# A change to a kernel

A Trainium2 kernel in raw Bass. Each change is traced through the code before it is run; then its result is given, and at the end why.

## The inputs

From the reference program:

~~~python
kernel_name = 'mk_early_fusion_d1_tok_img768_r4_755968'
~~~

The reference program's inputs, by name, type and shape:

~~~text
x: float32 [32, 64, 64, 3]
txt: float32 [32, 32, 192]
L0_tok_W: float32 [768, 192]
L0_tok_b: float32 [192]
L0_tok_pos_emb: float32 [16, 192]
L0_attn_Wq: float32 [192, 192]
L0_attn_bq: float32 [192]
L0_attn_Wk: float32 [192, 192]
L0_attn_bk: float32 [192]
L0_attn_Wv: float32 [192, 192]
L0_attn_bv: float32 [192]
L0_attn_Wo: float32 [192, 192]
L0_attn_bo: float32 [192]
L0_ffn_gate_w: float32 [8, 192]
L0_ffn_w13: float32 [8, 1024, 192]
L0_ffn_w2: float32 [8, 192, 512]
L0_ffn_norm_w: float32 [8, 192]
~~~

## The kernel

This version passes the check below. Parts that the changes do not touch are left out, as marked.

~~~python
from contextlib import ExitStack
import numpy as np
import concourse.bass as bass
from concourse import mybir
F32 = mybir.dt.float32
BF16 = mybir.dt.bfloat16
U32 = mybir.dt.uint32
ALU = mybir.AluOpType
ACT = mybir.ActivationFunctionType
AX = mybir.AxisListType
P = 128
B, IMG, PATCH, CH = 32, 64, 16, 3
NPATCH = (IMG // PATCH) ** 2
PDIM = PATCH * PATCH * CH
PK = PDIM // P
NTXT = 32
S = NPATCH + NTXT
D = 192
D0, D1 = P, D - P
HEADS, HD = 12, 16
HG = HEADS // 4
NT = B // 2
HALF = 64
N = B * S
E, H = 8, 512
MH = H // P
CAP = -(-5 * 2 * N // (4 * E))
CC, CR = 4, CAP // 4
ROW = D + E + 2
W_COL, ID_COL, RMS_COL = D, D + E, D + E + 1
SPP = E * CAP // P
FAR = 1.0e5
LN_EPS, RMS_EPS = 1e-5, 1e-6
assert CAP == 480 and N == 1536
def shape_constants():
    c = {}
    half = D // 2
# ... lines 38 to 46 left out
        for j, scale in ((0, HD ** -0.5), (1, 1.0)):
# ... lines 48 to 51 left out
    c["mask"] = np.tile(mask, (1, HEADS))
    live = np.zeros(P, bool)
    live[:S] = live[HALF:HALF + S] = True
    experts = np.tile(np.arange(E, dtype=np.float32), (P, 1))
# ... lines 56 to 64 left out
    before = (np.arange(P)[:, None] < np.arange(P)[None, :]) & live[:, None]
# ... lines 66 to 73 left out
SMALL = SPARE0 + SPP
PEEL = 6
STEPS = {"B": 1, "C": 1, "R1": 3, "R2": 8}
def build(nc, patches, txt, posb, tokb, tokw, wqkv, wo, gate, w13, w2, normw,
          rope, mask, small, order, ident, out):
    slots = nc.dram_tensor("slots", (E * CAP, ROW), F32, kind="Internal").ap()
    fused = nc.dram_tensor("patch_tokens", (B * NPATCH, D), F32, kind="Internal").ap()
    with ExitStack() as ctx:
        def sb(name, shape, dt=F32):
            return ctx.enter_context(nc.sbuf_tensor(name, shape, dt))
        def sem(name):
            return ctx.enter_context(nc.semaphore(name))
        ident_sb = sb("ident_sb", [P, P])
        rope_sb = sb("rope_sb", [P, 2, 2 * D])
        mask_sb = sb("mask_sb", [P, HEADS, S])
# ... lines 89 to 98 left out
        wo0_sb = sb("wo0_sb", [P, D])
        wo1_sb = sb("wo1_sb", [D1 + 1, D])
# ... lines 101 to 110 left out
        rc = sb("rc", [P, 2 * D])
        rs = sb("rs", [P, 2 * D])
        qk = sb("qk", [P, 2, HEADS, 32])
# ... lines 114 to 116 left out
        sm = sb("sm", [P, HEADS * S])
        mx = sb("mx", [P, HEADS])
        pr = sb("pr", [P, HEADS, 64])
        pT = sb("pT", [P, 2, HEADS // 2, P])
        rden = sb("rden", [P, HEADS])
        att = sb("att", [P, D])
        oT0 = sb("oT0", [P, P])
        oT1 = sb("oT1", [D1 + 1, P])
# ... lines 125 to 128 left out
        x2 = sb("x2", [P, 2, D])
        rows = sb("rows", [P, 4, ROW])
        x2T0 = sb("x2T0", [P, P])
        x2T1 = sb("x2T1", [D1, P])
        squares = sb("squares", [P, D])
        ssq = sb("ssq", [P, 2])
        ms = sb("ms", [P, 2])
        lg = sb("lg", [P, E])
# ... lines 137 to 141 left out
        count = sb("count", [P, E])
        pos = sb("pos", [P, 2, E])
# ... lines 144 to 147 left out
        gapd = sb("gapd", [P, 2])
        ratio = sb("ratio", [P, 2])
# ... lines 150 to 167 left out
        bank = [ctx.enter_context(nc.psum_tensor(f"bank{i}", [P, 512], F32)) for i in range(8)]
# ... lines 169 to 177 left out
        s_qkv = sem("qkv_product"); s_rope = sem("rope_parts"); s_qk = sem("qk_ready")
        s_v = sem("v_ready"); s_qkt = sem("qk_turned"); s_qkT = sem("qkT_ready")
        sA = sem("vector_step_A")
        s_sc = sem("scores"); s_sh = sem("scores_shifted"); s_exp = sem("exp_ready")
        s_pt = sem("probs_turned"); s_pT = sem("pT_ready"); sB = sem("vector_step_B")
        s_scread = sem("scores_read")
        s_pv = sem("values_product"); s_att = sem("attention_ready"); s_ot = sem("attention_turned")
        s_oT = sem("oT_ready"); s_proj = sem("projection"); s_var2 = sem("variance2_ready")
# ... lines 186 to 188 left out
        s_ms = sem("mean_square"); s_rms = sem("rms_ready"); s_gate = sem("logits")
        s_lg = sem("logits_copied"); s_top = sem("logits_sorted"); s_choice = sem("choice_ready")
        s_chosen = sem("chosen_ready"); s_diff = sem("logit_gap"); s_ratio = sem("ratio_ready")
        s_hots = sem("hots_ready"); s_pos = sem("positions"); s_slot = sem("slot_ready")
        s_disp = sem("slots_written"); sR1 = sem("vector_step_R1")
        sR2 = sem("vector_step_R2"); s_rowx = sem("row_x_ready")
# ... lines 195 to 201 left out
        def pipeline(eng, iteration):
            def stages(i):
                return ([0 <= i - k < NT for k in range(5)]
                        + [i % 2 == 1 and 5 <= i <= NT + 3, i % 2 == 0 and 6 <= i <= NT + 4])
            for i in range(PEEL):
                iteration(i, i // 2, i, i % 4, *stages(i))
            with eng.Fori(PEEL // 4, NT // 4 - 1) as turn:
                for k in range(PEEL, PEEL + 4):
                    iteration(turn * 4 + (k - 4), turn * 2 + (k // 2 - 2), PEEL, k % 4, *stages(k))
            for i in range(NT - 2, NT + 5):
                iteration(i, i // 2, i, i % 4, *stages(i))
        @block.sync
        def _(sp):
# ... lines 215 to 225 left out
            sp.dma_start(rope_sb[:, :, :], rope.rearrange("p (a b) -> p a b", a=2)).then_inc(s_const, 16)
            sp.dma_start(mask_sb[:, :, :], mask.rearrange("p (a b) -> p a b", a=HEADS)).then_inc(s_const, 16)
            sp.dma_start(small_sb[:, :], small).then_inc(s_const, 16)
            sp.dma_start(orderf_sb[:, :], order).then_inc(s_const, 16)
            sp.dma_start(wqkv0_sb[:, :], wqkv[0:P, :]).then_inc(s_wqkv, 16)
            sp.dma_start(wqkv1_sb[:, :], wqkv[P:D + 1, :]).then_inc(s_wqkv, 16)
            sp.dma_start(wo0_sb[:, :], wo[0:P, :]).then_inc(s_wo, 16)
            sp.dma_start(wo1_sb[:, :], wo[P:D + 1, :]).then_inc(s_wo, 16)
            sp.dma_start(gate_sb[:, 0, :], gate[0:P, :]).then_inc(s_wo, 16)
            sp.dma_start(gate_sb[0:D1, 1, :], gate[P:D, :]).then_inc(s_wo, 16)
            sp.wait_ge(s_ptok, 4)
            sp.dma_start(fused.rearrange("(g p) d -> p g d", p=P), ptok_sb[:, :, :]).then_inc(s_ptok_out, 16)
            sp.wait_ge(s_ptok_out, 16)
            fu = fused.rearrange("(t two s) d -> two s t d", two=2, s=NPATCH)
            for two in range(2):
                sp.dma_start(h_all[two * HALF:two * HALF + NPATCH, :, :], fu[two]).then_inc(s_ptok_in, 16)
            sp.wait_ge(s_zero, 1)
            sp.dma_start(out[N:N + CAP, :].rearrange("(c p) d -> p c d", p=CR),
# ... lines 244 to 246 left out
            def load_weights(e, par):
                sp.dma_start(w13a_sb[:, par, :], w13[bass.ds(e * D, P), :]).then_inc(s_w[par], 16)
                sp.dma_start(w13b_sb[:, par, :], w13[bass.ds(e * D + P, D1), :]).then_inc(s_w[par], 16)
                sp.dma_start(w2_sb[:, par, :, :],
                             w2[bass.ds(e * H, H), :].rearrange("(m p) d -> p m d", p=P)).then_inc(s_w[par], 16)
            def load_slots(e, par):
                sp.dma_start(zs[:, par, :, :],
                             slots[bass.ds(e * CAP, CAP), :].rearrange("(c p) r -> p c r", p=CR)).then_inc(s_zs[par], 16)
            load_weights(0, 0)
            load_weights(1, 1)
            sp.wait_ge(s_x2, NT)
            ho = out[0:N, :].rearrange("(b s) d -> b s d", s=S).rearrange("(t two) s d -> two s t d", two=2)
            for two in range(2):
                sp.dma_start(ho[two], h_all[two * HALF:two * HALF + S, :, :]).then_inc(s_h_out, 16)
            sp.wait_ge(s_disp, 32 * NT + 16)
            load_slots(0, 0)
            load_slots(1, 1)
# ... lines 264 to 272 left out
        def _(pe):
            pe.wait_ge(s_tokw, 16)
            pe.wait_ge(s_patch, 32)
            for g in range(4):
                for k in range(PK):
                    mm = pe.matmul(bank[g][:, 0:D], patch_sb[:, k, g * P:(g + 1) * P], tokw_sb[:, k, :],
                                   start=(k == 0), stop=(k == PK - 1))
                mm.then_inc(s_pe_tok, 1)
            pe.wait_ge(s_const, 16 * 5)
            pe.wait_ge(s_wqkv, 32)
# ... lines 283 to 285 left out
            def iteration(i, half, i0, quad, a, b, c, d, m, r1, r2):
                par = quad % 2
                if a:
                    pe.wait_ge(s_xn, i + 1)
                    if i0 >= 1:
                        pe.wait_ge(s_rope, i)
                    pe.transpose(bank[4][:, 0:P], xn[:, 0:D0], ident_sb[:, :])
                    pe.transpose(bank[4][0:D1, P:2 * P], xn[:, D0:D], ident_sb[:, :]).then_inc(s_xt, 1)
                if b:
                    pe.wait_ge(s_qkT, 5 * i)
# ... lines 296 to 298 left out
                    for g in range(HG):
                        for two in range(2):
                            lo = two * HALF
                            mm = pe.matmul(bank[g // 2][lo:lo + HALF, (g % 2) * 4 * S:(g % 2 + 1) * 4 * S],
                                           qT[:, q, g, lo:lo + HALF],
                                           kbd[:, q, two, g, :, :].rearrange("p a b -> p (a b)"),
                                           start=True, stop=True)
                    mm.then_inc(s_sc, 1)
                if c:
                    pe.wait_ge(s_pT, 2 * (i - 1))
# ... lines 309 to 311 left out
                    for p in range(HEADS // 2):
                        for two in range(2):
                            lo = two * HALF
                            w = 2 * (HD + 1)
                            mm = pe.matmul(bank[6][lo:lo + HALF, p * w:(p + 1) * w],
                                           pT[:, par, p, lo:lo + HALF],
                                           vbd[:, par, two, p, :, :].rearrange("p a b -> p (a b)"),
                                           start=True, stop=True)
                    mm.then_inc(s_pv, 1)
                if a:
                    pe.wait_ge(s_xT, i + 1)
                    x0 = xT0[:, :, :, :].rearrange("p a b c -> p (a b c)")
                    x1 = xT1[:, :, :, :].rearrange("p a b c -> p (a b c)")
                    pe.matmul(bank[4][:, 0:2 * D], x0[:, HALF:3 * HALF], wqkv0_sb[:, 0:2 * D], start=True, stop=False)
                    pe.matmul(bank[4][:, 0:2 * D], x1[:, HALF:3 * HALF], wqkv1_sb[:, 0:2 * D], start=False, stop=True)
                    if i0 >= 1:
                        pe.wait_ge(s_v, 4 * i)
                    for two in range(2):
                        o = bank[5][:, two * D:(two + 1) * D]
                        pe.matmul(o, x0[:, two * P:(two + 1) * P], wqkv0_sb[:, 2 * D:3 * D], start=True, stop=False)
                        mm = pe.matmul(o, x1[:, two * P:(two + 1) * P], wqkv1_sb[:, 2 * D:3 * D], start=False, stop=True)
                    mm.then_inc(s_qkv, 1)
                if d:
                    pe.wait_ge(s_x2, i - 2)
                    if i0 >= 4:
                        pe.wait_ge(s_lg, i - 3)
                    if i0 >= 6 and not par:
                        pe.wait_ge(sR2, STEPS["R2"] * (half - 3) + 2)
                    pe.transpose(bank[7][:, 0:P], x2[:, 1 - par, 0:D0], ident_sb[:, :])
                    pe.transpose(bank[7][0:D1, P:2 * P], x2[:, 1 - par, D0:D], ident_sb[:, :]).then_inc(s_x2t, 1)
                if b:
                    pe.wait_ge(s_exp, i)
                    for p in range(HEADS // 2):
                        mm = pe.transpose(bank[p // 3][:, (p % 3) * P:(p % 3 + 1) * P],
                                          pr[:, 2 * p:2 * p + 2, :].rearrange("p a b -> p (a b)"), ident_sb[:, :])
                        if p % 3 == 2:
                            mm.then_inc(s_pt, 1)
                if c:
                    pe.wait_ge(s_att, i - 1)
                    pe.transpose(bank[6][:, 0:P], att[:, 0:D0], ident_sb[:, :])
                    pe.transpose(bank[6][0:D1, P:2 * P], att[:, D0:D], ident_sb[:, :]).then_inc(s_ot, 1)
                if a:
                    pe.wait_ge(s_qk, i + 1)
                    for r in range(2):
                        for g in range(HG):
                            mm = pe.transpose(bank[2 + r][:, g * P:(g + 1) * P],
                                              qk[:, r, 4 * g:4 * g + 4, :].rearrange("p a b -> p (a b)"), ident_sb[:, :])
                        mm.then_inc(s_qkt, 1)
                if d:
                    pe.wait_ge(s_x2T, i - 2)
                elif r1:
                    pe.wait_ge(s_lg, i - 3)
                if r1:
                    pe.wait_ge(s_hots, half - 1)
                    p0 = 2 * P
                    pe.matmul(bank[7][:, p0:p0 + E], order_sb[:, 0:P], hots[:, 0, :], start=True, stop=True)
                    pe.matmul(bank[7][:, p0 + E:p0 + 2 * E], order_sb[:, 0:P], hots[:, 1, :], start=True, stop=False)
                    pe.matmul(bank[7][:, p0 + E:p0 + 2 * E], order_sb[:, P:2 * P], hots[:, 0, :], start=False, stop=True)
                    pe.matmul(bank[7][:, p0 + 2 * E:p0 + 3 * E], order_sb[:, P:2 * P], hots[:, 0, :], start=True, stop=False)
                    pe.matmul(bank[7][:, p0 + 2 * E:p0 + 3 * E], order_sb[:, P:2 * P], hots[:, 1, :],
                              start=False, stop=True).then_inc(s_pos, 1)
                if d:
                    pe.matmul(bank[7][:, 0:E], x2T0[:, :], gate_sb[:, 0, :], start=True, stop=False)
                    pe.matmul(bank[7][:, 0:E], x2T1[:, :], gate_sb[0:D1, 1, :], start=False, stop=True).then_inc(s_gate, 1)
                if c:
                    pe.wait_ge(s_oT, i - 1)
                    pe.matmul(bank[6][:, 0:D], oT0[:, :], wo0_sb[:, :], start=True, stop=False)
                    pe.matmul(bank[6][:, 0:D], oT1[:, :], wo1_sb[:, :], start=False, stop=True).then_inc(s_proj, 1)
            pipeline(pe, iteration)
            def turn(e, par):
                pe.wait_ge(s_zn, CC * (e + 1))
                for c in range(CC):
                    pe.transpose(bank[4][:, c * CR:(c + 1) * CR], zn[:, c, 0:D0], ident_sb[0:CR, 0:CR])
                    mm = pe.transpose(bank[5][0:D1, c * CR:(c + 1) * CR], zn[:, c, D0:D], ident_sb[0:CR, 0:CR])
                mm.then_inc(s_zt, 1)
            def expert(e, e0, par, more):
                pe.wait_ge(s_w[par], 24 * (e - par) + 48)
                pe.wait_ge(s_z, 2 * (e + 1))
                for m in range(MH):
# ... lines 391 to 393 left out
                    for r in range(2):
                        cols = slice(r * H + m * P, r * H + (m + 1) * P)
                        pe.matmul(bank[q + r][:, 0:CAP], w13a_sb[:, par, cols], z0[:, par, :], start=True, stop=False)
                        mm = pe.matmul(bank[q + r][:, 0:CAP], w13b_sb[:, par, cols], z1[:, par, :], start=False, stop=True)
                    mm.then_inc(s_up, 1)
                if more:
                    turn(e + 1, 1 - par)
                pe.wait_ge(s_hT, MH * (e + 1))
                for c in range(CC):
# ... lines 403 to 408 left out
                    if c % 2 == 1:
                        mm.then_inc(s_down, 1)
            turn(0, 0)
            expert(0, 0, 0, True)
# ... lines 413 to 419 left out
        def _(act):
            act.wait_ge(s_ones, 1)
            def iteration(i, half, i0, quad, a, b, c, d, m, r1, r2):
                par = quad % 2
                if a:
                    act.wait_ge(s_xt, i + 1)
                    if i0 >= 1:
                        act.wait_ge(s_qkv, i)
                    for n, xT, at in ((P, xT0, 0), (D1, xT1, P)):
                        turned = bank[4][0:n, at:at + P].rearrange("p (a c) -> p a c", a=2)
                        ins = act.copy(xT[0:n, :, :, :], turned.unsqueeze(2).to_broadcast([n, 2, 2, HALF]))
                    ins.then_inc(s_xT, 1)
                if d:
                    act.wait_ge(s_x2, i - 2)
                    if i0 >= 5:
                        act.wait_ge(s_ms, i - 4)
                    act.activation(squares[:, :], x2[:, 1 - par, :], ACT.Square, scale=D ** -0.5,
                                   accum_out=ssq[:, 1 - par:2 - par]).then_inc(s_ssq, 1)
                    if i0 >= 6:
                        act.wait_ge(s_disp, 32 * (i - 6) + 16)
                    act.copy(rows[:, (quad + 1) % 4, 0:D],
                             x2[:, 1 - par, :]).then_inc(s_rowx, 1)
                if r1:
                    act.wait_ge(s_diff, half - 1)
                    if i0 >= 6:
                        act.wait_ge(sR2, STEPS["R2"] * (half - 2))
                    act.activation(ratio[:, :], gapd[:, :], ACT.Exp).then_inc(s_ratio, 1)
                if b:
                    act.wait_ge(s_sh, i)
                    if i0 >= 2:
                        act.wait_ge(s_pt, 2 * (i - 1))
                    act.activation(pr[:, :, 0:S], sm[:, :].rearrange("p (h k) -> p h k", k=S), ACT.Exp).then_inc(s_exp, 1)
                if a:
                    act.wait_ge(s_qkv, i + 1)
                    if i0 >= 2:
                        act.wait_ge(s_pv, i - 1)
                    for two in range(2):
                        for odd in range(2):
                            lo = odd * HALF
                            act.copy(vbd[lo:lo + HALF, par, two, :, odd, 0:HD],
                                     bank[5][lo:lo + HALF, two * D:(two + 1) * D].rearrange(
                                         "p (a b d) -> p a b d", b=2, d=HD)[:, :, odd, :]).then_inc(s_v, 1)
                if b:
                    for r in range(2):
                        act.wait_ge(s_pt, 2 * (i - 1) + r + 1)
                        if r == 0 and i0 >= 3:
                            act.wait_ge(s_pv, i - 2)
                        act.copy(pT[:, 1 - par, 3 * r:3 * r + 3, :].rearrange("p a b -> p (a b)"),
                                 bank[r][:, 0:3 * P]).then_inc(s_pT, 1)
                if d:
                    act.wait_ge(s_x2t, i - 2)
                    if i0 >= 4:
                        act.wait_ge(s_gate, i - 3)
                    act.copy(x2T0[:, :], bank[7][:, 0:P])
                    act.copy(x2T1[:, :], bank[7][0:D1, P:2 * P]).then_inc(s_x2T, 1)
                if c:
                    act.wait_ge(s_ot, i - 1)
                    if i0 >= 3:
                        act.wait_ge(s_proj, i - 2)
                    act.copy(oT0[:, :], bank[6][:, 0:P])
                    act.copy(oT1[0:D1, :], bank[6][0:D1, P:2 * P]).then_inc(s_oT, 1)
                if a:
                    act.wait_ge(s_qkt, 2 * i + 1)
                    if i0 >= 2:
                        act.wait_ge(s_sc, i - 1)
                    act.copy(qT[:, par, :, :].rearrange("p a b -> p (a b)"), bank[2][:, 0:3 * P]).then_inc(s_qkT, 1)
                    act.wait_ge(s_qkt, 2 * i + 2)
                    for j in range(4):
                        rows_k = bank[3][32 * j:32 * j + 32, 0:3 * P].rearrange("p (g two k) -> p two g k", g=HG, two=2)
                        act.copy(kbd[32 * j:32 * j + 32, par, :, :, j, :], rows_k[:, :, :, 0:S]).then_inc(s_qkT, 1)
            pipeline(act, iteration)
            def prepare(e, e0, par):
                act.wait_ge(s_zt, e + 1)
                if e0 >= 2:
                    act.wait_ge(s_up, MH * (e - 1))
                idx = e
                act.mul(z0[:, par, :], bank[4][:, 0:CAP], nw0_sb[:, bass.ds(idx, 1)]).then_inc(s_z, 1)
                act.mul(z1[:, par, :], bank[5][0:D1, 0:CAP], nw1_sb[:, bass.ds(idx, 1)]).then_inc(s_z, 1)
            def expert(e, e0, par, more):
                for m in range(MH):
# ... lines 500 to 520 left out
        def _(dve):
# ... lines 522 to 531 left out
            dve.memset(vbd[0:HALF, :, :, :, 0, HD:HD + 1], 1.0)
            dve.memset(vbd[HALF:P, :, :, :, 1, HD:HD + 1], 1.0).then_inc(s_ones, 1)
            dve.wait_ge(s_posb, 32)
            dve.tensor_tensor(posb_sb[:, :], posb_sb[:, :], tokb_sb[:, :], ALU.add).then_inc(s_posum, 1)
            dve.wait_ge(s_posum, 1)
            for g in range(4):
                dve.wait_ge(s_pe_tok, g + 1)
                dve.tensor_tensor(ptok_sb[:, g, :], bank[g][:, 0:D], posb_sb[:, :], ALU.add).then_inc(s_ptok, 1)
            dve.wait_ge(s_const, 16 * 5)
            dve.tensor_copy(zero_sb[:, :, ID_COL], small_sb[:, SPARE0:SPARE0 + SPP]).then_inc(s_zero, 1)
# ... lines 542 to 552 left out
            dve.wait_ge(s_pre, 4)
            dve.tensor_scalar(ve1[:, :], mv[:, :, 1], LN_EPS, None, ALU.add).then_inc(s_stat, 1)
            dve.wait_ge(s_rstd1, 1)
            def norm1(t, t0):
                if t0 >= 1:
                    dve.wait_ge(s_xt, t)
                dve.tensor_scalar(xn[:, :], h_all[:, bass.ds(t, 1), :].rearrange("p a d -> p (a d)"),
                                  mv[:, bass.ds(t, 1), 0], rstd1[:, bass.ds(t, 1)],
                                  ALU.subtract, ALU.mult).then_inc(s_xn, 1)
            def steps(sem_, name, t):
                k = [0]
                def link(ins, wait=True):
                    k[0] += 1
                    ins.then_inc(sem_, 1)
                    if wait:
                        dve.wait_ge(sem_, STEPS[name] * t + k[0])
                def done():
                    assert k[0] == STEPS[name], (name, k[0])
                return link, done
            norm1(0, 0)
            def iteration(i, half, i0, quad, a, b, c, d, m, r1, r2):
                par = quad % 2
                if d:
                    dve.wait_ge(s_rstd2, i - 2)
                    if i0 >= 5:
                        dve.wait_ge(s_rowx, i - 4)
                        dve.wait_ge(s_x2t, i - 4)
                    dve.tensor_scalar(x2[:, 1 - par, :], h_all[:, bass.ds(i - 3, 1), :].rearrange("p a d -> p (a d)"),
                                      mv2[:, 0:1], rstd2[:, :], ALU.subtract, ALU.mult).then_inc(s_x2, 1)
                if m:
                    q = par
                    dve.wait_ge(s_gate, i - 3)
                    dve.tensor_copy(lg[:, :], bank[7][:, 0:E]).then_inc(s_lg, 1)
                    dve.wait_ge(s_ones, 1)
                    dve.wait_ge(s_lg, i - 3)
                    dve.max(top[:, q, :], lg[:, :]).then_inc(s_top, 1)
                    dve.wait_ge(s_ones, 1)
                    dve.wait_ge(s_top, i - 3)
                    dve.max_index(choice[:, q, :], top[:, q, :], lg[:, :]).then_inc(s_choice, 1)
                    dve.wait_ge(s_choice, i - 3)
                    dve.tensor_copy(chosen[:, 2 * q:2 * q + 2], choice[:, q, 0:2]).then_inc(s_chosen, 1)
                    if r1:
                        dve.wait_ge(s_chosen, i - 3)
                if r1:
                    link, done = steps(sR1, "R1", half - 2)
                    dve.tensor_tensor(gapd[:, :], top[:, :, 1], top[:, :, 0], ALU.subtract).then_inc(s_diff, 1)
                    ex = small_sb[:, EXP0:EXP0 + E].unsqueeze(1).to_broadcast([P, 4, E])
                    link(dve.tensor_tensor(hot[:, :, :, :].rearrange("p a b e -> p (a b) e"), ex,
                                           chosen[:, :].unsqueeze(2).to_broadcast([P, 4, E]), ALU.is_equal))
                    dve.tensor_tensor(hots[:, :, :], hot[:, :, 0, :], hot[:, :, 1, :], ALU.add).then_inc(s_hots, 1)
                    link(dve.tensor_scalar(base[:, :], chosen[:, :], float(CAP), small_sb[:, GAP0:GAP0 + 1],
                                           ALU.mult, ALU.add), wait=False)
                    link(dve.tensor_copy(over[:, :], chosen[:, :]), wait=False)
                    done()
                if r2:
                    link, done = steps(sR2, "R2", half - 3)
                    dve.wait_ge(s_pos, half - 2)
                    p0 = 2 * P
                    link(dve.tensor_tensor(pos[:, :, :], bank[7][:, p0:p0 + 2 * E].rearrange("p (a e) -> p a e", a=2),
                                           count[:, :].unsqueeze(1).to_broadcast([P, 2, E]), ALU.add))
                    link(dve.tensor_tensor(count[:, :], bank[7][:, p0 + 2 * E:p0 + 3 * E], count[:, :], ALU.add), wait=False)
                    dve.tensor_tensor(posk[:, :, :, :], hot[:, :, :, :],
                                      pos[:, :, :].unsqueeze(2).to_broadcast([P, 2, 2, E]), ALU.mult)
                    dve.wait_ge(s_ratio, half - 2)
                    link(dve.tensor_scalar(total[:, :], ratio[:, :], 1.0, None, ALU.add))
                    link(dve.tensor_reduce(pk[:, :], posk[:, :, :, :].rearrange("p a b e -> p (a b) e"), AX.X, ALU.add),
                         wait=False)
                    link(dve.reciprocal(wts[:, :, 0], total[:, :]))
                    link(dve.tensor_tensor(base[:, :], base[:, :], pk[:, :], ALU.add), wait=False)
                    dve.tensor_tensor(wts[:, :, 1], wts[:, :, 0], ratio[:, :], ALU.mult)
                    link(dve.tensor_scalar(over[:, :], pk[:, :], float(CAP), FAR, ALU.is_ge, ALU.mult))
                    if i0 >= 6:
                        dve.wait_ge(s_disp, 64 * (half - 3) + 16)
                    dve.tensor_tensor(slot[:, :],
                                      over[:, :], base[:, :], ALU.add)
                    link(dve.tensor_tensor(wk[:, :, :, :], hot[:, :, :, :],
                                           wts[:, :, :].unsqueeze(3).to_broadcast([P, 2, 2, E]), ALU.mult))
                    dve.tensor_tensor(rows[:, (quad + 2) % 4:(quad + 2) % 4 + 2, W_COL:W_COL + E], wk[:, :, 0, :], wk[:, :, 1, :],
                                      ALU.add).then_inc(s_slot, 1)
                    done()
                if b:
                    link, done = steps(sB, "B", i - 1)
                    dve.wait_ge(s_sc, i)
                    if i0 >= 2:
                        dve.wait_ge(s_exp, i - 1)
                    dve.tensor_tensor(sm[:, 0:8 * S], bank[0][:, 0:8 * S],
                                      mask_sb[:, 0:8, :].rearrange("p a b -> p (a b)"), ALU.add)
                    dve.tensor_tensor(sm[:, 8 * S:12 * S], bank[1][:, 0:4 * S],
                                      mask_sb[:, 8:12, :].rearrange("p a b -> p (a b)"), ALU.add).then_inc(s_scread, 1)
                    dve.wait_ge(s_scread, i)
                    sm3 = sm[:, :].rearrange("p (h k) -> p h k", k=S)
                    link(dve.tensor_reduce(mx[:, :], sm3, AX.X, ALU.max))
                    dve.tensor_tensor(sm3, sm3, mx[:, :].unsqueeze(2).to_broadcast([P, HEADS, S]),
                                      ALU.subtract).then_inc(s_sh, 1)
                    done()
                if a:
                    dve.wait_ge(s_qkv, i + 1)
                    if i0 >= 1:
                        dve.wait_ge(s_qk, i)
                    q2 = bank[4][:, 0:2 * D]
                    dve.tensor_tensor(rc[:, :], q2, rope_sb[:, 0, :], ALU.mult)
                    pairs = q2.rearrange("p (n two) -> p n two", two=2)
                    rs2 = rs[:, :].rearrange("p (n two) -> p n two", two=2)
                    sn2 = rope_sb[:, 1, :].rearrange("p (n two) -> p n two", two=2)
                    dve.tensor_tensor(rs2[:, :, 0], pairs[:, :, 1], sn2[:, :, 0], ALU.mult)
                    dve.tensor_tensor(rs2[:, :, 1], pairs[:, :, 0], sn2[:, :, 1], ALU.mult).then_inc(s_rope, 1)
                if c:
                    link, done = steps(sC, "C", i - 2)
                    dve.wait_ge(s_pv, i - 1)
                    o4 = bank[6][:, 0:HEADS * (HD + 1)].rearrange("p (h d) -> p h d", h=HEADS)
                    link(dve.reciprocal(rden[:, :], o4[:, :, HD]))
                    if i0 >= 3:
                        dve.wait_ge(s_ot, i - 2)
                    dve.tensor_tensor(att[:, :].rearrange("p (h d) -> p h d", h=HEADS), o4[:, :, 0:HD],
                                      rden[:, :].unsqueeze(2).to_broadcast([P, HEADS, HD]),
                                      ALU.mult).then_inc(s_att, 1)
                if a and i0 + 1 < NT:
                    norm1(i + 1, i0 + 1)
                if c:
                    dve.wait_ge(s_proj, i - 1)
                    ht = h_all[:, bass.ds(i - 2, 1), :].rearrange("p a d -> p (a d)")
                    dve.tensor_tensor(ht, bank[6][:, 0:D], ht, ALU.add).then_inc(s_res, 1)
                    dve.wait_ge(s_ones, 1)
                    dve.wait_ge(s_res, i - 1)
                    dve.bn_stats(st2[:, :], ht).then_inc(s_st2, 1)
                    dve.wait_ge(s_ones, 1)
                    dve.wait_ge(s_st2, i - 1)
                    dve.bn_aggr(mv2[:, :], st2[:, :]).then_inc(s_mv2, 1)
                    dve.wait_ge(s_mv2, i - 1)
                    if i0 >= 3:
                        dve.wait_ge(s_rstd2, i - 2)
                    dve.tensor_scalar(ve2[:, :], mv2[:, 1:2], LN_EPS, None, ALU.add).then_inc(s_var2, 1)
                    done()
            pipeline(dve, iteration)
            def scale(e, e0, par):
                dve.wait_ge(s_zs[par], 8 * (e - par) + 16)
                if e0 >= 1:
                    dve.wait_ge(s_zt, e)
                if e0 >= 2:
                    dve.wait_ge(s_add, 64 * (e - 1))
                dve.tensor_copy(tok[:, par, :], zs[:, par, :, ID_COL]).then_inc(s_tok, 1)
                for c in range(CC):
                    dve.tensor_scalar(zn[:, c, :], zs[:, par, c, 0:D], zs[:, par, c, RMS_COL:RMS_COL + 1],
                                      None, ALU.mult).then_inc(s_zn, 1)
            def expert(e, e0, par, more):
                if more:
                    scale(e + 1, e0 + 1, 1 - par)
                for m in range(MH):
# ... lines 701 to 703 left out
                    dve.tensor_tensor(hT[:, m, :], sg[:, m % 2, :], bank[2 * (m % 2) + 1][:, 0:CAP],
                                      ALU.mult).then_inc(s_hT, 1)
                for r in range(2):
                    dve.wait_ge(s_down, 2 * e + r + 1)
                    if e0 >= 1 and r == 0:
                        dve.wait_ge(s_yw, CC * e)
                    dve.tensor_tensor(yx[:, 2 * r:2 * r + 2, :],
                                      bank[6 + r][0:CR, 0:2 * D].rearrange("p (a d) -> p a d", a=2),
                                      zs[:, par, 2 * r:2 * r + 2, 0:D], ALU.add).then_inc(s_yx, 1)
            scale(0, 0, 0)
            expert(0, 0, 0, True)
# ... lines 715 to 721 left out
        def _(pool):
            pool.memset(h_all[32:64, :, :], 0.0)
            pool.memset(h_all[96:P, :, :], 0.0).then_inc(s_gaps, 1)
            pool.wait_ge(s_zero, 1)
            pool.dma_start(slots.rearrange("(p r) c -> p r c", p=P), zero_sb[:, :, :]).then_inc(s_disp, 16)
            pool.wait_ge(s_const, 16 * 5)
            pool.wait_ge(s_stat, 1)
            pool.tensor_tensor(rstd1[:, :], ve1[:, :], small_sb[:, POW0:POW0 + NT], ALU.pow).then_inc(s_rstd1, 1)
            def iteration(i, half, i0, quad, a, b, c, d, m, r1, r2):
                par = quad % 2
                if d:
                    q = 1 - par
                    pool.wait_ge(s_ssq, i - 2)
                    pool.tensor_tensor(ms[:, q:q + 1], ssq[:, q:q + 1], small_sb[:, EPS0:EPS0 + 1],
                                       ALU.add).then_inc(s_ms, 1)
                    pool.wait_ge(s_ms, i - 2)
                    if i0 >= 6:
                        pool.wait_ge(s_disp, 32 * (i - 6) + 16)
                        pool.wait_ge(s_ms, i - 2)
                    r = (quad + 1) % 4
                    pool.tensor_copy(rows[:, r, ID_COL:ID_COL + 1], small_sb[:, bass.ds(i + (IDS0 - 3), 1)])
                    pool.tensor_tensor(rows[:, r, RMS_COL:RMS_COL + 1], ms[:, q:q + 1],
                                       small_sb[:, POW0:POW0 + 1], ALU.pow).then_inc(s_rms, 1)
                if a:
                    pool.wait_ge(s_rope, i + 1)
                    if i0 >= 1:
                        pool.wait_ge(s_qkt, 2 * i)
                    if i0 == PEEL:
                        pool.wait_ge(s_hots, half - 2)
                        pool.wait_ge(s_rowx, i - 5)
                    pool.tensor_tensor(qk[:, :, :, 0:HD].rearrange("p a h d -> p (a h) d"),
                                       rc[:, :].rearrange("p (h d) -> p h d", d=HD),
                                       rs[:, :].rearrange("p (h d) -> p h d", d=HD), ALU.add).then_inc(s_qk, 1)
                if i0 == PEEL:
                    pool.wait_ge(s_disp, 16)
                for t, q in ([(i - 6, par)] if i0 >= 6 else []) + ([(i - 5, 1)] if i0 == NT + 4 else []):
                    pool.wait_ge(s_ones, 1)
                    pool.wait_ge(s_slot, half - 2)
                    pool.wait_ge(s_rms, t + 1)
                    pool.wait_ge(s_rowx, t + 1)
                    for k in range(2):
                        pool.indirect_dma_start(
                            out=slots, out_offset=bass.IndirectOffsetOnAxis(
                                ap=slot[:, 2 * q + k:2 * q + k + 1], axis=0),
                            in_=rows[:, (quad + 2 + (q - par)) % 4, :], in_offset=None,
                            bounds_check=E * CAP - 1, oob_is_err=False).then_inc(s_disp, 16)
                if c:
                    pool.wait_ge(s_var2, i - 1)
                    if i0 >= 3:
                        pool.wait_ge(s_x2, i - 2)
                    pool.tensor_tensor(rstd2[:, :], ve2[:, :], small_sb[:, POW0:POW0 + 1],
                                       ALU.pow).then_inc(s_rstd2, 1)
# ... lines 774 to 786 left out
_INS = ["patches", "txt", "posb", "tokb", "tokw", "wqkv", "wo", "gate", "w13", "w2", "normw",
        "rope", "mask", "small", "order", "ident"]
def kernel(x, txt, L0_tok_W, L0_tok_b, L0_tok_pos_emb, L0_attn_Wq, L0_attn_bq, L0_attn_Wk, L0_attn_bk,
# ... lines 790 to 796 left out
    arrays = {
        "patches": flat.transpose(1, 0, 2),
        "txt": a["txt"],
        "posb": np.tile(a["L0_tok_pos_emb"], (P // NPATCH, 1)),
        "tokb": np.tile(a["L0_tok_b"][None, :], (P, 1)),
# ... lines 802 to 814 left out
    for name in _INS:
        arr = np.ascontiguousarray(arrays[name])
        feeds[f"in_{name}"] = arr
        args.append(nc.dram_tensor(f"in_{name}", arr.shape, mybir.dt.from_np(arr.dtype), kind="ExternalInput").ap())
    args.append(nc.dram_tensor("out_rows", (N + CAP, D), F32, kind="ExternalOutput").ap())
# ... lines 820 to 823 left out
~~~

## The check

Each version is built for the chip and then run in the instruction-level simulator with its race detector on. The run must end, and the outputs must be finite and agree with the reference within bounds. A version can fail by a data race, a semaphore race, a deadlock, NaN or inf, wrong values, a read of memory that it has not written, or a refusal by the build. The simulator fills memory that was never written with NaN and refuses most reads of bytes that still belong to an earlier tile.

## Change 1, to the kernel above

~~~diff
--- before.py
+++ after.py
@@ -331,6 +331,17 @@
                         pe.matmul(o, x0[:, two * P:(two + 1) * P], wqkv0_sb[:, 2 * D:3 * D], start=True, stop=False)
                         mm = pe.matmul(o, x1[:, two * P:(two + 1) * P], wqkv1_sb[:, 2 * D:3 * D], start=False, stop=True)
                     mm.then_inc(s_qkv, 1)
+                if c:
+                    pe.wait_ge(s_att, i - 1)
+                    pe.transpose(bank[6][:, 0:P], att[:, 0:D0], ident_sb[:, :])
+                    pe.transpose(bank[6][0:D1, P:2 * P], att[:, D0:D], ident_sb[:, :]).then_inc(s_ot, 1)
+                if b:
+                    pe.wait_ge(s_exp, i)
+                    for p in range(HEADS // 2):
+                        mm = pe.transpose(bank[p // 3][:, (p % 3) * P:(p % 3 + 1) * P],
+                                          pr[:, 2 * p:2 * p + 2, :].rearrange("p a b -> p (a b)"), ident_sb[:, :])
+                        if p % 3 == 2:
+                            mm.then_inc(s_pt, 1)
                 if d:
                     pe.wait_ge(s_x2, i - 2)
                     if i0 >= 4:
@@ -339,17 +350,6 @@
                         pe.wait_ge(sR2, STEPS["R2"] * (half - 3) + 2)
                     pe.transpose(bank[7][:, 0:P], x2[:, 1 - par, 0:D0], ident_sb[:, :])
                     pe.transpose(bank[7][0:D1, P:2 * P], x2[:, 1 - par, D0:D], ident_sb[:, :]).then_inc(s_x2t, 1)
-                if b:
-                    pe.wait_ge(s_exp, i)
-                    for p in range(HEADS // 2):
-                        mm = pe.transpose(bank[p // 3][:, (p % 3) * P:(p % 3 + 1) * P],
-                                          pr[:, 2 * p:2 * p + 2, :].rearrange("p a b -> p (a b)"), ident_sb[:, :])
-                        if p % 3 == 2:
-                            mm.then_inc(s_pt, 1)
-                if c:
-                    pe.wait_ge(s_att, i - 1)
-                    pe.transpose(bank[6][:, 0:P], att[:, 0:D0], ident_sb[:, :])
-                    pe.transpose(bank[6][0:D1, P:2 * P], att[:, D0:D], ident_sb[:, :]).then_inc(s_ot, 1)
                 if a:
                     pe.wait_ge(s_qk, i + 1)
                     for r in range(2):
@@ -357,6 +357,10 @@
                             mm = pe.transpose(bank[2 + r][:, g * P:(g + 1) * P],
                                               qk[:, r, 4 * g:4 * g + 4, :].rearrange("p a b -> p (a b)"), ident_sb[:, :])
                         mm.then_inc(s_qkt, 1)
+                if c:
+                    pe.wait_ge(s_oT, i - 1)
+                    pe.matmul(bank[6][:, 0:D], oT0[:, :], wo0_sb[:, :], start=True, stop=False)
+                    pe.matmul(bank[6][:, 0:D], oT1[:, :], wo1_sb[:, :], start=False, stop=True).then_inc(s_proj, 1)
                 if d:
                     pe.wait_ge(s_x2T, i - 2)
                 elif r1:
@@ -373,10 +377,6 @@
                 if d:
                     pe.matmul(bank[7][:, 0:E], x2T0[:, :], gate_sb[:, 0, :], start=True, stop=False)
                     pe.matmul(bank[7][:, 0:E], x2T1[:, :], gate_sb[0:D1, 1, :], start=False, stop=True).then_inc(s_gate, 1)
-                if c:
-                    pe.wait_ge(s_oT, i - 1)
-                    pe.matmul(bank[6][:, 0:D], oT0[:, :], wo0_sb[:, :], start=True, stop=False)
-                    pe.matmul(bank[6][:, 0:D], oT1[:, :], wo1_sb[:, :], start=False, stop=True).then_inc(s_proj, 1)
             pipeline(pe, iteration)
             def turn(e, par):
                 pe.wait_ge(s_zn, CC * (e + 1))
@@ -429,26 +429,17 @@
                         turned = bank[4][0:n, at:at + P].rearrange("p (a c) -> p a c", a=2)
                         ins = act.copy(xT[0:n, :, :, :], turned.unsqueeze(2).to_broadcast([n, 2, 2, HALF]))
                     ins.then_inc(s_xT, 1)
-                if d:
-                    act.wait_ge(s_x2, i - 2)
-                    if i0 >= 5:
-                        act.wait_ge(s_ms, i - 4)
-                    act.activation(squares[:, :], x2[:, 1 - par, :], ACT.Square, scale=D ** -0.5,
-                                   accum_out=ssq[:, 1 - par:2 - par]).then_inc(s_ssq, 1)
-                    if i0 >= 6:
-                        act.wait_ge(s_disp, 32 * (i - 6) + 16)
-                    act.copy(rows[:, (quad + 1) % 4, 0:D],
-                             x2[:, 1 - par, :]).then_inc(s_rowx, 1)
-                if r1:
-                    act.wait_ge(s_diff, half - 1)
-                    if i0 >= 6:
-                        act.wait_ge(sR2, STEPS["R2"] * (half - 2))
-                    act.activation(ratio[:, :], gapd[:, :], ACT.Exp).then_inc(s_ratio, 1)
                 if b:
                     act.wait_ge(s_sh, i)
                     if i0 >= 2:
                         act.wait_ge(s_pt, 2 * (i - 1))
                     act.activation(pr[:, :, 0:S], sm[:, :].rearrange("p (h k) -> p h k", k=S), ACT.Exp).then_inc(s_exp, 1)
+                if c:
+                    act.wait_ge(s_ot, i - 1)
+                    if i0 >= 3:
+                        act.wait_ge(s_proj, i - 2)
+                    act.copy(oT0[:, :], bank[6][:, 0:P])
+                    act.copy(oT1[0:D1, :], bank[6][0:D1, P:2 * P]).then_inc(s_oT, 1)
                 if a:
                     act.wait_ge(s_qkv, i + 1)
                     if i0 >= 2:
@@ -472,12 +463,21 @@
                         act.wait_ge(s_gate, i - 3)
                     act.copy(x2T0[:, :], bank[7][:, 0:P])
                     act.copy(x2T1[:, :], bank[7][0:D1, P:2 * P]).then_inc(s_x2T, 1)
-                if c:
-                    act.wait_ge(s_ot, i - 1)
-                    if i0 >= 3:
-                        act.wait_ge(s_proj, i - 2)
-                    act.copy(oT0[:, :], bank[6][:, 0:P])
-                    act.copy(oT1[0:D1, :], bank[6][0:D1, P:2 * P]).then_inc(s_oT, 1)
+                if d:
+                    act.wait_ge(s_x2, i - 2)
+                    if i0 >= 5:
+                        act.wait_ge(s_ms, i - 4)
+                    act.activation(squares[:, :], x2[:, 1 - par, :], ACT.Square, scale=D ** -0.5,
+                                   accum_out=ssq[:, 1 - par:2 - par]).then_inc(s_ssq, 1)
+                    if i0 >= 6:
+                        act.wait_ge(s_disp, 32 * (i - 6) + 16)
+                    act.copy(rows[:, (quad + 1) % 4, 0:D],
+                             x2[:, 1 - par, :]).then_inc(s_rowx, 1)
+                if r1:
+                    act.wait_ge(s_diff, half - 1)
+                    if i0 >= 6:
+                        act.wait_ge(sR2, STEPS["R2"] * (half - 2))
+                    act.activation(ratio[:, :], gapd[:, :], ACT.Exp).then_inc(s_ratio, 1)
                 if a:
                     act.wait_ge(s_qkt, 2 * i + 1)
                     if i0 >= 2:
@@ -572,6 +572,53 @@
             norm1(0, 0)
             def iteration(i, half, i0, quad, a, b, c, d, m, r1, r2):
                 par = quad % 2
+                if m:
+                    dve.wait_ge(s_gate, i - 3)
+                    dve.tensor_copy(lg[:, :], bank[7][:, 0:E]).then_inc(s_lg, 1)
+                if r2:
+                    link_r2, done_r2 = steps(sR2, "R2", half - 3)
+                    dve.wait_ge(s_pos, half - 2)
+                    p0 = 2 * P
+                    link_r2(dve.tensor_tensor(pos[:, :, :], bank[7][:, p0:p0 + 2 * E].rearrange("p (a e) -> p a e", a=2),
+                                              count[:, :].unsqueeze(1).to_broadcast([P, 2, E]), ALU.add))
+                    link_r2(dve.tensor_tensor(count[:, :], bank[7][:, p0 + 2 * E:p0 + 3 * E], count[:, :], ALU.add),
+                            wait=False)
+                if b:
+                    link, done = steps(sB, "B", i - 1)
+                    dve.wait_ge(s_sc, i)
+                    if i0 >= 2:
+                        dve.wait_ge(s_exp, i - 1)
+                    dve.tensor_tensor(sm[:, 0:8 * S], bank[0][:, 0:8 * S],
+                                      mask_sb[:, 0:8, :].rearrange("p a b -> p (a b)"), ALU.add)
+                    dve.tensor_tensor(sm[:, 8 * S:12 * S], bank[1][:, 0:4 * S],
+                                      mask_sb[:, 8:12, :].rearrange("p a b -> p (a b)"), ALU.add).then_inc(s_scread, 1)
+                    dve.wait_ge(s_scread, i)
+                    sm3 = sm[:, :].rearrange("p (h k) -> p h k", k=S)
+                    link(dve.tensor_reduce(mx[:, :], sm3, AX.X, ALU.max))
+                    dve.tensor_tensor(sm3, sm3, mx[:, :].unsqueeze(2).to_broadcast([P, HEADS, S]),
+                                      ALU.subtract).then_inc(s_sh, 1)
+                    done()
+                if c:
+                    link, done = steps(sC, "C", i - 2)
+                    dve.wait_ge(s_pv, i - 1)
+                    o4 = bank[6][:, 0:HEADS * (HD + 1)].rearrange("p (h d) -> p h d", h=HEADS)
+                    link(dve.reciprocal(rden[:, :], o4[:, :, HD]))
+                    if i0 >= 3:
+                        dve.wait_ge(s_ot, i - 2)
+                    dve.tensor_tensor(att[:, :].rearrange("p (h d) -> p h d", h=HEADS), o4[:, :, 0:HD],
+                                      rden[:, :].unsqueeze(2).to_broadcast([P, HEADS, HD]),
+                                      ALU.mult).then_inc(s_att, 1)
+                if a:
+                    dve.wait_ge(s_qkv, i + 1)
+                    if i0 >= 1:
+                        dve.wait_ge(s_qk, i)
+                    q2 = bank[4][:, 0:2 * D]
+                    dve.tensor_tensor(rc[:, :], q2, rope_sb[:, 0, :], ALU.mult)
+                    pairs = q2.rearrange("p (n two) -> p n two", two=2)
+                    rs2 = rs[:, :].rearrange("p (n two) -> p n two", two=2)
+                    sn2 = rope_sb[:, 1, :].rearrange("p (n two) -> p n two", two=2)
+                    dve.tensor_tensor(rs2[:, :, 0], pairs[:, :, 1], sn2[:, :, 0], ALU.mult)
+                    dve.tensor_tensor(rs2[:, :, 1], pairs[:, :, 0], sn2[:, :, 1], ALU.mult).then_inc(s_rope, 1)
                 if d:
                     dve.wait_ge(s_rstd2, i - 2)
                     if i0 >= 5:
@@ -579,10 +626,10 @@
                         dve.wait_ge(s_x2t, i - 4)
                     dve.tensor_scalar(x2[:, 1 - par, :], h_all[:, bass.ds(i - 3, 1), :].rearrange("p a d -> p (a d)"),
                                       mv2[:, 0:1], rstd2[:, :], ALU.subtract, ALU.mult).then_inc(s_x2, 1)
+                if a and i0 + 1 < NT:
+                    norm1(i + 1, i0 + 1)
                 if m:
                     q = par
-                    dve.wait_ge(s_gate, i - 3)
-                    dve.tensor_copy(lg[:, :], bank[7][:, 0:E]).then_inc(s_lg, 1)
                     dve.wait_ge(s_ones, 1)
                     dve.wait_ge(s_lg, i - 3)
                     dve.max(top[:, q, :], lg[:, :]).then_inc(s_top, 1)
@@ -605,12 +652,8 @@
                     link(dve.tensor_copy(over[:, :], chosen[:, :]), wait=False)
                     done()
                 if r2:
-                    link, done = steps(sR2, "R2", half - 3)
-                    dve.wait_ge(s_pos, half - 2)
-                    p0 = 2 * P
-                    link(dve.tensor_tensor(pos[:, :, :], bank[7][:, p0:p0 + 2 * E].rearrange("p (a e) -> p a e", a=2),
-                                           count[:, :].unsqueeze(1).to_broadcast([P, 2, E]), ALU.add))
-                    link(dve.tensor_tensor(count[:, :], bank[7][:, p0 + 2 * E:p0 + 3 * E], count[:, :], ALU.add), wait=False)
+                    link, done = link_r2, done_r2
+                    dve.wait_ge(sR2, STEPS["R2"] * (half - 3) + 2)
                     dve.tensor_tensor(posk[:, :, :, :], hot[:, :, :, :],
                                       pos[:, :, :].unsqueeze(2).to_broadcast([P, 2, 2, E]), ALU.mult)
                     dve.wait_ge(s_ratio, half - 2)
@@ -630,44 +673,6 @@
                     dve.tensor_tensor(rows[:, (quad + 2) % 4:(quad + 2) % 4 + 2, W_COL:W_COL + E], wk[:, :, 0, :], wk[:, :, 1, :],
                                       ALU.add).then_inc(s_slot, 1)
                     done()
-                if b:
-                    link, done = steps(sB, "B", i - 1)
-                    dve.wait_ge(s_sc, i)
-                    if i0 >= 2:
-                        dve.wait_ge(s_exp, i - 1)
-                    dve.tensor_tensor(sm[:, 0:8 * S], bank[0][:, 0:8 * S],
-                                      mask_sb[:, 0:8, :].rearrange("p a b -> p (a b)"), ALU.add)
-                    dve.tensor_tensor(sm[:, 8 * S:12 * S], bank[1][:, 0:4 * S],
-                                      mask_sb[:, 8:12, :].rearrange("p a b -> p (a b)"), ALU.add).then_inc(s_scread, 1)
-                    dve.wait_ge(s_scread, i)
-                    sm3 = sm[:, :].rearrange("p (h k) -> p h k", k=S)
-                    link(dve.tensor_reduce(mx[:, :], sm3, AX.X, ALU.max))
-                    dve.tensor_tensor(sm3, sm3, mx[:, :].unsqueeze(2).to_broadcast([P, HEADS, S]),
-                                      ALU.subtract).then_inc(s_sh, 1)
-                    done()
-                if a:
-                    dve.wait_ge(s_qkv, i + 1)
-                    if i0 >= 1:
-                        dve.wait_ge(s_qk, i)
-                    q2 = bank[4][:, 0:2 * D]
-                    dve.tensor_tensor(rc[:, :], q2, rope_sb[:, 0, :], ALU.mult)
-                    pairs = q2.rearrange("p (n two) -> p n two", two=2)
-                    rs2 = rs[:, :].rearrange("p (n two) -> p n two", two=2)
-                    sn2 = rope_sb[:, 1, :].rearrange("p (n two) -> p n two", two=2)
-                    dve.tensor_tensor(rs2[:, :, 0], pairs[:, :, 1], sn2[:, :, 0], ALU.mult)
-                    dve.tensor_tensor(rs2[:, :, 1], pairs[:, :, 0], sn2[:, :, 1], ALU.mult).then_inc(s_rope, 1)
-                if c:
-                    link, done = steps(sC, "C", i - 2)
-                    dve.wait_ge(s_pv, i - 1)
-                    o4 = bank[6][:, 0:HEADS * (HD + 1)].rearrange("p (h d) -> p h d", h=HEADS)
-                    link(dve.reciprocal(rden[:, :], o4[:, :, HD]))
-                    if i0 >= 3:
-                        dve.wait_ge(s_ot, i - 2)
-                    dve.tensor_tensor(att[:, :].rearrange("p (h d) -> p h d", h=HEADS), o4[:, :, 0:HD],
-                                      rden[:, :].unsqueeze(2).to_broadcast([P, HEADS, HD]),
-                                      ALU.mult).then_inc(s_att, 1)
-                if a and i0 + 1 < NT:
-                    norm1(i + 1, i0 + 1)
                 if c:
                     dve.wait_ge(s_proj, i - 1)
                     ht = h_all[:, bass.ds(i - 2, 1), :].rearrange("p a d -> p (a d)")
~~~

### Trace

1. Hunks in order.
- PE: the `att` transposes (bank 6, `s_ot`) and `pr` transposes (banks 0/1, `s_pt`) move ahead of the `x2` transposes (bank 7, `s_x2t`). The projection (bank 6, `s_proj`) moves ahead of the position and gate matmuls (bank 7).
- ACT: Square, the `rows` copy and the `ratio` Exp move from before the scores Exp to after the `x2T` copies. The `oT` copies move up, to just after the Exp.
- DVE: the `lg` copy and the `pos`/`count` adds move to the top as `link_r2`. Blocks b, c (first half) and a (rope) follow, then `x2`, `norm1`, the rest of m, r1, and the rest of r2 behind a new `sR2` wait.
- No shape, tile or count is added. Pool is unchanged.

2. Is there a cycle in the first trips? At i=0 only a runs: PE xt, ACT xT, PE qkv, ACT vbd, DVE rope, Pool qk, PE qkt, ACT qT/kbd. At i=1, b joins: PE scores, DVE `s_sh`, ACT Exp, PE `pr` transposes. ACT then reads `s_qkv >= 2`, issued by PE before its `s_exp` wait. At i=2, c joins: PE waits `s_att >= 1` before `s_exp >= 2`. DVE reaches att after b, with `s_pv` already issued, and ACT needs `s_sh` and, from PE trip 1, `s_pt >= 2` for Exp. ACT's `s_ot` is ahead on PE. No cycle.

3. Does d close a loop, since Pool waits `s_ssq, i - 2` before its qk add? At i=3: DVE rope, then `x2` (`s_rstd2 >= 1`, from Pool trip 2); PE transposes it before waiting `s_qk`. ACT copies `x2T` on `s_x2t >= 1`, then Square raises `s_ssq` to 1. Pool then adds qk, PE transposes it, and ACT copies qT. The chain runs forward because PE's d transposes stand before `pe.wait_ge(s_qk, i + 1)`.

4. The r1 trip, i=5 (half=2). DVE top: `s_gate >= 2`, from PE trip 4. After `x2` and `norm1` it sets `s_diff` 1 and `s_hots` 1 without waiting on this trip's projection. ACT's `ratio` wait `s_diff >= 1` is met, then qT. PE does the projection on `s_oT >= 4`, which ACT raised early, then positions on `s_x2T >= 3` and `s_hots >= 1`, then gate. Forward again.

5. The r2 trip, i=6 (half=3). DVE: `s_gate >= 3`, `s_pos >= 1`, both from PE trip 5, then `sR2` reaches 2. PE's d waits `s_lg >= 3` and `sR2 >= 2`, both met at the top. Later `s_ratio >= 1` comes from ACT trip 5, `s_disp >= 16` from the zero fill. A middle trip, i=10 (half=5): `s_disp >= 144`, meaning tiles through 3, scattered in Pool trip 9, whose `s_slot >= 2` was raised in DVE trip 8. Closed.

6. i=18: d and r2, no a: `s_gate >= 15`; PE waits `sR2 >= 50`, i.e. 8*6+2. i=19: d is false, m and r1 true; PE takes `elif r1` and waits `s_lg >= 16`, issued at DVE's top. i=20: r2 only, `s_pos >= 8`; later waits include `sR2 >= 58` and `s_ratio >= 8`, and `s_disp >= 464` covers tiles through 13. Pool's own scatters at 20 wait on `s_slot >= 8`. No stall.

7. Do the split counters hold? R2 links: pos 1, count 2, total 3, pk 4, reciprocal 5, base 6, over 7, wk 8. The closure keeps its `k` across the b and c blocks. The final c `done()` may now be the R1 or R2 closure, since r1/r2 rebind it after the first c half. Those closures hold 3 and 8 and pass their assertion; no C link follows, and sC received its single increment. No build failure there.

8. Bank 7. PE trip i-1 now issues positions then gate; DVE's `s_gate, i - 3` precedes the `pos` read, so the gate write has landed. PE's next write waits for both `s_lg` and, on even trips, two sR2 counts. ACT's read follows `s_x2t`, and PE's positions follow `s_x2T`. At i=20 no gate was issued in 19, so `s_pos` alone suffices. Later bank 7 down products sit behind `s_hT`, which DVE raises after that read.

9. Bank 6: att transposes after `s_att`, ACT read after `s_ot`, projection after `s_oT`, DVE read after `s_proj`. The following pv write's guards at lines 309 to 311 are left out, but DVE's residual read still ends the trip as before. Banks 0/1: DVE read, `s_sh`, Exp, `s_exp`, PE write, ACT read; the next scores wait for `s_qkT, 5 * i`, raised after the pT copies on ACT. Bank 4 keeps `s_rope`, bank 5 keeps `s_v`.

10. SBUF reuse with the late Square and rows copy. `x2[:, 1 - par]` at i=7 held tile 2: `s_rowx >= 3` and `s_x2t >= 3` cover both late ACT reads and the PE read. `ssq` reuse waits `s_ms >= 3`. `rows` at i=7, slot 0, held tile 0: `s_disp >= 48` covers both its scatters. DVE's weight columns go to tiles i-6 and i-5, not ACT's tile i-3.

11. `ratio`: at i=7 ACT waits `sR2 >= 8`, after wk's link and thus after the `wts` product. `gapd` rewritten at i=7 is behind `s_ratio >= 1` of trip 6. `oT` reuse waits `s_proj`, `pr` waits `s_pt`, `att` waits `s_ot`, `x2T` waits `s_gate`.

12. Does late `x2` collide with `mv2` or `rstd2`? Pool's overwrite waits `s_x2, i - 2`. `bn_aggr` comes after `x2` on DVE, a strict FIFO queue, with the `s_res` and `s_st2` waits between. The Trainium skill warns that a same-engine read after write needs a semaphore: `lg` is read after `s_lg`, `pos` after the link wait and `sR2 + 2`, `rden` after the C link. `rstd2` is waited on before `x2`. `s_rstd2` at the old head guarded nothing in b, c or a: `sm`, `att`, `rc` have `s_exp`, `s_ot`, `s_qk`.

13. Could `s_disp` be met by other DMAs' partial increments? Before tile i-6's scatter, Pool waits `32 * (i - 6) + 16` itself when d holds, so ACT's later-placed wait on the same value cannot be filled by tile i-6 early. DVE's wait precedes `s_slot`, which gates the scatter. `sR2` has one incrementing engine. Closed.

14. Forecast: the changed order looks sound. The riskiest new access is the early `pos`/`count` read of bank 7, closed by `dve.wait_ge(s_gate, i - 3)` before it and PE's `sR2 ... + 2` after it. The remaining doubt is in omitted PE waits.

Verdict before the run: it passes the check (chance of passing: 88 in 100).

### Result

The version passed the check.

## Why change 1 passed

A near version deadlocked:

~~~text
DeadlockException: Deadlock detected!
simulate(): machine quiescent with 46 timeline(s) still parked — deadlock:
  core 0 I-1490: parked on SemWait { wait: SyncWait { sync_type: semaphore, id: 149, ant_name: Some("x2_turned"), wait_mode: sem_ge_imm, wait_value: Some(1), wait_reg: None }, receive_overhead_ns: 8 }
  core 0 I-2356: parked on SemWait { wait: SyncWait { sync_type: semaphore, id: 141, ant_name: Some("projection"), wait_mode: sem_ge_imm, wait_value: Some(2), wait_reg: None }, receive_overhead_ns: 7 }
[cut]
~~~

From that version to this one:

~~~diff
--- before.py
+++ after.py
@@ -343,11 +343,4 @@
                         if p % 3 == 2:
                             mm.then_inc(s_pt, 1)
-                if a:
-                    pe.wait_ge(s_qk, i + 1)
-                    for r in range(2):
-                        for g in range(HG):
-                            mm = pe.transpose(bank[2 + r][:, g * P:(g + 1) * P],
-                                              qk[:, r, 4 * g:4 * g + 4, :].rearrange("p a b -> p (a b)"), ident_sb[:, :])
-                        mm.then_inc(s_qkt, 1)
                 if d:
                     pe.wait_ge(s_x2, i - 2)
@@ -358,4 +351,15 @@
                     pe.transpose(bank[7][:, 0:P], x2[:, 1 - par, 0:D0], ident_sb[:, :])
                     pe.transpose(bank[7][0:D1, P:2 * P], x2[:, 1 - par, D0:D], ident_sb[:, :]).then_inc(s_x2t, 1)
+                if a:
+                    pe.wait_ge(s_qk, i + 1)
+                    for r in range(2):
+                        for g in range(HG):
+                            mm = pe.transpose(bank[2 + r][:, g * P:(g + 1) * P],
+                                              qk[:, r, 4 * g:4 * g + 4, :].rearrange("p a b -> p (a b)"), ident_sb[:, :])
+                        mm.then_inc(s_qkt, 1)
+                if c:
+                    pe.wait_ge(s_oT, i - 1)
+                    pe.matmul(bank[6][:, 0:D], oT0[:, :], wo0_sb[:, :], start=True, stop=False)
+                    pe.matmul(bank[6][:, 0:D], oT1[:, :], wo1_sb[:, :], start=False, stop=True).then_inc(s_proj, 1)
                 if d:
                     pe.wait_ge(s_x2T, i - 2)
@@ -374,8 +378,4 @@
                     pe.matmul(bank[7][:, 0:E], x2T0[:, :], gate_sb[:, 0, :], start=True, stop=False)
                     pe.matmul(bank[7][:, 0:E], x2T1[:, :], gate_sb[0:D1, 1, :], start=False, stop=True).then_inc(s_gate, 1)
-                if c:
-                    pe.wait_ge(s_oT, i - 1)
-                    pe.matmul(bank[6][:, 0:D], oT0[:, :], wo0_sb[:, :], start=True, stop=False)
-                    pe.matmul(bank[6][:, 0:D], oT1[:, :], wo1_sb[:, :], start=False, stop=True).then_inc(s_proj, 1)
             pipeline(pe, iteration)
             def turn(e, par):
~~~

The easiest break is the ACT reorder. `act.activation(squares...)`, which raises `s_ssq`, now stands after `act.wait_ge(s_x2t, i - 2)`, and Pool waits `s_ssq, i - 2` before its qk add. PE's x2 transposes must therefore be issued before `pe.wait_ge(s_qk, i + 1)`, and this version keeps that order.

At i=3 PE raises `s_x2t` to 1, ACT copies x2T and runs Square, `s_ssq` reaches 1, and Pool adds qk and raises `s_qk` to 4.

The near version placed the qk transposes first. PE then waits `s_qk >= 4`, Pool waits `s_ssq >= 1`, ACT waits `x2_turned >= 1`, and that increment lies behind PE's own wait. The message prints `x2_turned` with value 1, which fits ACT at i=3. It also prints `projection` with value 2, likely DVE's `dve.wait_ge(s_proj, i - 1)` at i=3, a victim of stalled PE. The Pool and PE waits are not in the printed part.

Moving the projection is not needed to break this cycle. The rule comes from the code: an in-order queue must issue an increment before any wait that depends on it.

On a chip. No chip run of this version is shown, and a pass in the simulator leaves that open.

The trace in hindsight. The forecast was right. Step 3 decided it, following `x2` through `s_x2t`, `s_ssq` and `s_qk` and naming the order "because PE's d transposes stand before `pe.wait_ge(s_qk, i + 1)`", which is the cycle of the near version.

Step 14 puts the bank 7 `pos`/`count` read forward as riskiest; the near run points to step 3's order instead. Step 9 rests on left-out guards before the values product, and step 8's remark on later down products rests partly on left-out expert lines. The pass settles those doubts for the simulator's run only.

To carry over. When blocks are reordered on several in-order queues at once, follow each moved increment through every engine back to its own queue at the first trip where the stage is live. Here, the producer of `s_x2t` had to precede PE's `s_qk` wait once Square moved behind the x2T copies.
